# A change to a kernel

A Trainium2 kernel in raw Bass. Each change is traced through the code before it is run; then its result is given, and at the end why.

## The inputs

From the reference program:

~~~python
kernel_name = 'mk_early_fusion_embed_d1_tok_img256_r4_a2ace6'
~~~

The reference program's inputs, by name, type and shape:

~~~text
x: float32 [8, 64, 64, 64]
x_txt: int32 [8, 128]
L0_tok_Wq: float32 [64, 64]
L0_tok_bq: float32 [64]
L0_tok_Wk: float32 [64, 64]
L0_tok_bk: float32 [64]
L0_tok_Wv: float32 [64, 64]
L0_tok_bv: float32 [64]
L0_tok_Wo: float32 [64, 64]
L0_tok_bo: float32 [64]
L0_txt_shared_embedding: float32 [12504, 64]
L0_txt_hash_weights_table: float32 [25000, 2]
L0_attn_Wf: float32 [64, 512]
L0_attn_Uf: float32 [128, 512]
L0_attn_bf: float32 [512]
L0_attn_Wb: float32 [64, 512]
L0_attn_Ub: float32 [128, 512]
L0_attn_bb: float32 [512]
L0_attn_Wd: float32 [256, 512]
L0_attn_Ud: float32 [128, 512]
L0_attn_bd: float32 [512]
L0_attn_Wo: float32 [128, 64]
L0_attn_bo: float32 [64]
L0_ffn_attention_mask: float32 [8, 1, 1, 1024]
L0_ffn_wr: float32 [64, 1]
L0_ffn_br: float32 [1]
L0_ffn_w1: float32 [64, 256]
L0_ffn_b1: float32 [256]
L0_ffn_w2: float32 [256, 64]
L0_ffn_b2: float32 [64]
~~~

## The kernel

This version passes the check below. Parts that the changes do not touch are left out, as marked.

~~~python
from contextlib import ExitStack
import concourse.bass as bass
from concourse import mybir
F32 = mybir.dt.float32
F16 = mybir.dt.float16
BF16 = mybir.dt.bfloat16
I32 = mybir.dt.int32
ALU = mybir.AluOpType
ACT = mybir.ActivationFunctionType
AX = mybir.AxisListType
B, D, W = 8, 64, 64
GS, NH = 8, 8
T_IMG, T_TXT = (W // GS) ** 2, 128
T = T_IMG + T_TXT
# ... lines 15 to 18 left out
TOK = T * B
CH_T = 16
CC = CH_T * B
CHUNKS = T // CH_T
TXT_CHUNKS = T_TXT // CH_T
IMG_CHUNKS = T_IMG // CH_T
HALF = T // 2
# ... lines 26 to 37 left out
SEED_IDENT = H_SCALE * U_SCALE / SEED_SCALE
Z_ACT = 0.5 / (H_SCALE * U_SCALE)
NEG = -30000.0
ROOT_MAGIC = float(0x5f3759df)
GELU_C, GELU_S = 0.044715, 0.7978845608028654
PA = {}
_at = 0
# ... lines 45 to 51 stand in the diff
PA_STRIP, PA_ENC, PA_DEC = PA["Uf"][0], PA["Ud"][0], PA["bd"][0]
PB = {}
_at = 0
for _name, _n in (("center", 128), ("mean", 128), ("boA", 1), ("w1", 256), ("wr", 128)):
    PB[_name] = (_at, _at + _n)
    _at += _n
# ... lines 58 to 64 left out
BUFS = 4
EARLY = 2
BLOCKS = PAIRS * 4
def build(nc, xg, xt, ids, table, hashw, packa, packb, packc, biasx, maskc, out):
    with ExitStack() as ctx:
        def sb(name, shape, dt=F32):
            return ctx.enter_context(nc.sbuf_tensor(name, shape, dt))
# ... lines 72 to 80 left out
        def A(name, rows=128):
            return ca[0:rows, PA[name][0]:PA[name][1]]
        def Bc(name, rows=D):
            return cb[0:rows, PB[name][0]:PB[name][1]]
        def Cc(name):
            return cc[:, PC[name][0]:PC[name][1]]
        X = sb("X", [128, BUFS, BLOCKS * 128])
# ... lines 88 to 130 left out
        WC = sb("WC", [128, 2 * 512], F16)
# ... lines 132 to 149 left out
        var, var_nh, rstd, rt, ru, three_half = [sb(n, [128, 1]) for n in ("var", "var_nh", "rstd", "rt", "ru", "three_half")]
        xn = sb("xn", [65, CC])
        h2 = sb("h2", [D, CC])
        wrow = sb("wrow", [128, TOK])
        usq = sb("usq", [128, 256])
        uin2 = sb("uin2", [128, 256])
        uth = sb("uth", [128, 256])
# ... lines 157 to 163 stand in the diff
        ones16 = sb("ones16", [HALF, 2], BF16)
        keep = sb("keep", [128, CHUNKS])
        fin = sb("fin", [128, CHUNKS, D])
        zA, zB, p_small, p_a, p_b, p_x0, p_x1, p_t = [psum(n) for n in (
            "zA", "zB", "p_small", "p_a", "p_b", "p_x0", "p_x1", "p_t")]
        p_x = [p_x0, p_x1]
# ... lines 170 to 172 left out
        s_xt = [sem(f"s_xt{i}") for i in range(BUFS)]
        L = {n: [sem(f"s_{n}{d}") for d in range(2)] for n in (
            "zgfi zo gates ogate prod cell osc tanhc ha hfull hb".split())}
        S = {n: sem("s_" + n) for n in (
            "consts qsum q_mm qm k_mm qk score_mm negmax exp rsum pt_mm pt y_mm yrow yt_mm ys_up ys_down o_mm h1 "
            "m2_mm m2 btok ident16 wk wc ua ul bias_hi bias_lo "
# ... lines 179 to 185 stand in the diff
        AHEAD = STRIPS - 2
        STEADY = range(-3, AHEAD)
        UP, DOWN = slice(0, D), slice(D, 128)
        def after(queue, semaphore, count):
            if count > 0:
                queue.wait_ge(semaphore, count)
# ... lines 192 to 197 left out
        def txt_cols(tile, rows, j):
            return tile[rows, T_IMG * B + j * 512:T_IMG * B + j * 512 + 512]
# ... lines 200 to 203 left out
        CENTRE_AT = {EARLY: (19, 20), EARLY + 1: (53, 54)}
        SPREAD_AT = {EARLY: (34, 35), EARLY + 1: (67, 68)}
        def decoder_weights(n):
            net, g, half = n // 8, n % 8 // 2, n % 2
            c = slice(g * 128 + half * 64, g * 128 + half * 64 + 64)
            src = A(("Ud", "Wd0", "Wd1")[net])[:, c]
            at = (2 * 512 if net == 0 else (net - 1) * 512) + c.start
            high, low = (Ua, Ul) if net == 0 else (Wda, Wdl)
            return src, high[:, at:at + 64], low[:, at:at + 64], (2.0 if g == 0 else 1.0) * U_SCALE
        WEIGHT_PIECES = 24
        HIGH_AT, LOW_AT = 84, 90
        tc = [p_x0[:, B * (1 + d):B * (2 + d)] for d in range(2)]
        dec_mul = p_x[0][:, 2 * B:5 * B]
        z_bank = (zA, p_a)
        o_bank = (zB, p_small)
        def third(ap, k):
# ... lines 220 to 235 stand in the diff
            queue.dma_start(out[k0 * CC:k1 * CC, :].rearrange("(k p) d -> p k d", p=128),
                            fin[:, k0:k1, :]).then_inc(S["out"], 16)
        @block.sync
        def _(sp):
            def pixels(n):
                after(sp, S["qsum"], n - BUFS + 1)
                after(sp, S["score_mm"], n - BUFS + 1)
                sp.dma_start(X[:, n % BUFS, :], xg[n]).then_inc(s_xg[n % BUFS], 16)
# ... lines 244 to 272 left out
            sp.wait_ge(S["out"], 16 * CHUNKS // STORE_CHUNKS)
        @block.gpsimd
        def _(pool):
# ... lines 276 to 285 left out
            def mod(val, m):
                rest(val, m)
                h_(pool.tensor_scalar(hm[:, :], val, 0.0, float(m), ALU.is_lt, ALU.mult))
# ... lines 289 to 303 left out
            h_(pool.tensor_scalar(small[:, :], idf[:, :], float(HASH_IC), None, ALU.is_lt))
# ... lines 305 to 313 left out
            def gathers(k0, k1, landed):
                for k in reversed(range(k0, k1)):
                    for h in range(2):
# ... lines 317 to 319 left out
                        ).then_inc(landed, 16)
# ... lines 321 to 323 left out
                    ).then_inc(landed, 16)
            half = TXT_CHUNKS // 2
            def text_sums(n, j):
                c = slice(j * half, j * half + half)
                for h in range(2):
                    pool.tensor_tensor(emb[:, h, c, :], emb[:, h, c, :],
                                       hwt[:, c, h:h + 1].broadcast_to([128, half, D]), ALU.mult).then_inc(S["tmul"], 1)
                pool.wait_ge(S["tmul"], 2 * n + 2)
                pool.tensor_tensor(txt[:, c, :], emb[:, 0, c, :], emb[:, 1, c, :], ALU.add).then_inc(S["txt"], 1)
            def text_centred(n, j):
# ... lines 334 to 337 left out
                pool.tensor_tensor(txtn[:, c, :], txt[:, c, :],
                                   tmean[:, c].rearrange("p (b o) -> p b o", o=1).broadcast_to([128, half, D]),
# ... lines 340 to 352 left out
            pool.memset(ones16[:, :], 1.0).then_inc(S["memset"], 1)
# ... lines 354 to 362 left out
            for r in range(3):
                for m, (o, a, b, op) in enumerate(((tr2, troot, troot, ALU.mult), (tr3, tr2, tv_nh, ALU.mult),
# ... lines 365 to 370 left out
            pool.tensor_scalar(A("bd")[:, 1:4], A("bd")[:, 1:4], SEED_SCALE, None, ALU.mult).then_inc(S["small_w"], 1)
            pool.tensor_scalar(A("bd")[:, 0:1], A("bd")[:, 0:1], 2.0 * SEED_SCALE, None, ALU.mult).then_inc(S["small_w"], 1)
            pool.tensor_scalar(A("Wo"), A("Wo"), 1.0 / H_SCALE, None, ALU.mult).then_inc(S["small_w"], 1)
            for w in ("w2a", "w2b"):
                pool.tensor_scalar(A(w), A(w), 0.5, None, ALU.mult).then_inc(S["small_w"], 1)
# ... lines 376 to 378 left out
            def image_newton(c):
                q, col = c - EARLY, slice(c, c + 1)
                pool.wait_ge(S["iseed"], 4 * q + 4)
                for r in range(3):
                    for m, (o, a, b, op) in enumerate(((irt[:, :], rcol[:, col], rcol[:, col], ALU.mult),
# ... lines 384 to 390 left out
            for r in range(3):
                for m, (o, a, b, op) in enumerate(((ett[:, :], troot[:, early], troot[:, early], ALU.mult),
# ... lines 393 to 397 left out
            image_newton(EARLY + 1)
            def newton(k):
                pool.wait_ge(S["vseed"], k + 1)
                for r in range(3):
                    for m, (o, a, b, op) in enumerate(((rt, rstd, rstd, ALU.mult), (ru, rt, var_nh, ALU.mult),
                                                       (rt, ru, three_half, ALU.add), (rstd, rt, rstd, ALU.mult))):
# ... lines 404 to 413 stand in the diff
                return pe.matmul(o, l, r, start=start, stop=stop, skip_group_check=True)
            def query(n):
                pe.wait_ge(S["qsum"], n + 1)
                after(pe, S["qm"], n)
                mm(p_small[:, 0:32], A("wq"), strip_queries(n)).then_inc(S["q_mm"], 1)
            def query_key(n):
                pe.wait_ge(S["qm"], n + 1)
                after(pe, S["qk"], n)
                mm(p_a[:, :], A("wk"), qm[:, :]).then_inc(S["k_mm"], 1)
            def scores(n):
                pe.wait_ge(S["qk"], n + 1)
                after(pe, S["exp"], n)
                mm(p_b[:, :], mk[:, 0:128], mk[:, 128:640], stop=False)
                for j in range(4):
                    for p in range(PAIRS):
                        r = j * PAIRS + p
                        last = mm(p_b[32 * p:32 * p + 32, j * 128:j * 128 + 128], qk[:, 32 * r:32 * r + 32],
                                  X[:, n % BUFS, r * 128:r * 128 + 128], start=False)
                last.then_inc(S["score_mm"], 1)
            def probs_out(n):
                pe.wait_ge(S["exp"], n + 1)
                after(pe, S["pt"], n)
                for j in range(4):
                    last = pe.transpose(p_t[:, j * 128:j * 128 + 128], prob[:, j * 128:j * 128 + 128], A("ident"))
                last.then_inc(S["pt_mm"], 1)
            def pixel_sums(n):
# ... lines 440 to 442 left out
                for j in range(4):
                    for p in range(PAIRS):
                        r = j * PAIRS + p
                        last = mm(zA[32 * p:32 * p + 32, j * 128:j * 128 + 128],
                                  probT[:, j * 128 + 32 * p:j * 128 + 32 * p + 32], XT[:, n % BUFS, r * 128:r * 128 + 128])
                last.then_inc(S["y_mm"], 1)
            def sums_out(n):
# ... lines 450 to 452 left out
                for j in range(4):
                    last = pe.transpose(p_x0[:, j * 128:j * 128 + 128], yrow[:, j * 128:j * 128 + 128], A("ident"))
                last.then_inc(S["yt_mm"], 1)
            def attn_out(n):
                after(pe, S["h1"], n)
                for e in range(2):
                    mm(zB[0:D, 32 * e:32 * e + 32], A(f"res{e}"), strip_queries(n), start=(e == 0), stop=False)
# ... lines 460 to 463 left out
                for q in range(4):
                    last = mm(zB[0:D, 0:64], M2[:, q * 64:q * 64 + 64], ysb[:, q * 64:q * 64 + 64], start=False)
                last.then_inc(S["o_mm"], 1)
            def last_probs_out(j):
                if j == 0:
                    pe.wait_ge(S["exp"], STRIPS)
                ins = pe.transpose(p_b[:, j * 128:j * 128 + 128], prob[:, j * 128:j * 128 + 128], A("ident"))
                if j == 3:
                    ins.then_inc(S["pt_mm"], 1)
            def last_pixel_sums(j, h):
# ... lines 474 to 477 left out
                for p in range(PAIRS):
                    r = (j * PAIRS + p) * 128 + 64 * h
                    ins = mm(p_b[32 * p:32 * p + 32, j * 128 + 64 * h:j * 128 + 64 * h + 64],
# ... lines 481 to 512 left out
            def value_out_weights():
# ... lines 514 to 516 left out
                mm(p_x1[0:D, 256:257], Cc("wo"), Cc("bv"), start=False).then_inc(S["m2_mm"], 1)
            def centre(c0, c1, o):
                mm(o[:, c0 * CC:c1 * CC], Bc("center"), h1T[:, c0 * CC:c1 * CC]).then_inc(S["cen"], 1)
            def variances(c0, c1, o):
                for k in range(c0, c1):
                    last = mm(o[:, k:k + 1], sqT[:, k * CC:k * CC + CC], Bc("mean")[:, 0:1])
                last.then_inc(S["var"], 1)
            def spread_roots(c0, c1, col, o):
                for k in range(c0, c1):
                    last = mm(o[:, k * CC:k * CC + CC], col[:, k - c0:k - c0 + 1].broadcast_to([128, 128]), A("ident"))
                last.then_inc(S["bc_mm"], 1)
# ... lines 528 to 580 left out
            for k in range(TXT_CHUNKS // 2, TXT_CHUNKS):
                last = text_normal(k, p_t)
            last.then_inc(S["tn_mm"], 1)
            PIXEL_AT = (18, 21, 22, 25, 26, 29, 30, 33)
            def beside(hs):
# ... lines 586 to 612 left out
                for c in LATE:
# ... lines 614 to 625 left out
                    elif hs == CENTRE_AT[c][1] + 3:
                        pe.wait_ge(S["sq"], 2 + q)
                        mm(p_t[:, CC:CC + 1], sqT[:, c * CC:c * CC + CC], Bc("mean")[:, 0:1]).then_inc(S["var"], 1)
# ... lines 629 to 659 left out
            def inputs(d, t, first=False):
                token = t if d == 0 else -t + (T - 2)
                cols = bass.ds(token * B, 2 * B)
                pe.wait_ge(L["gates"][d], t + 1)
                for g in range(4):
# ... lines 665 to 669 left out
                    last = mm(z_pair(g, d), WC[:, w], xc, start=False)
                    if first and g == 2:
                        last.then_inc(L["zgfi"][d], 1)
                    elif first and g == 3:
                        last.then_inc(L["zo"][d], 1)
            def recur(d, net, t, par, h_high=None, h_low=None):
# ... lines 676 to 684 left out
                for g in range(3):
                    last = low(g)
                last.then_inc(L["zgfi"][d], 1)
# ... lines 688 to 690 left out
            def enc_body(c, ahead, extra=None):
                for u in range(CH_T):
# ... lines 693 to 704 left out
                    if extra is not None:
                        extra(2 * CH_T * c + 2 * u + 1)
# ... lines 707 to 721 left out
            with pe.Fori(BESIDE_CHUNKS, CHUNKS - 1) as c:
                enc_body(c, True)
            enc_body(CHUNKS - 1, False)
# ... lines 725 to 732 left out
            for g in range(4):
                for d in range(2):
                    c = slice(d * 512 + g * 128, d * 512 + g * 128 + 128)
                    for part, state in ((Wda, ha), (Wdl, ha), (Wda, hb)):
                        last = mm(p_t[:, 8 * g:8 * g + 8], part[:, c], state[d][:, :],
                                  start=(g == 0 and d == 0 and part is Wda and state is ha))
            last.then_inc(S["lat"], 1)
            pe.wait_ge(S["zcs"], 2)
            def mlp(u, k):
                if u == 1:
                    pe.wait_ge(L["hfull"][0], CH_T * k + (T + CH_T))
                    mm(p_t[0:D, 0:CC], A("Wo"), hist[:, :]).then_inc(S["f_mm"], 1)
                elif u == 2:
                    pe.wait_ge(S["h2"], k + 1)
                    mm(p_small[:, 0:CC], Bc("center"), h2[:, :]).then_inc(S["fcen"], 1)
                elif u == 4:
                    pe.wait_ge(S["fsq"], k + 1)
                    mm(p_a[:, 0:1], sq[:, :], Bc("mean")[:, 0:1]).then_inc(S["fvar"], 1)
                elif u == 7:
                    pe.wait_ge(S["newton"], 12 * k + 12)
                    mm(p_a[:, CC:2 * CC], rstd[:, :].broadcast_to([128, 128]), A("ident")).then_inc(S["fbc"], 1)
                elif u in (8, 9):
                    h = u - 8
                    pe.wait_ge(S["xn"], k + 1)
                    mm(p_b[:, h * 128:h * 128 + 128], Bc("w1", 65)[:, h * 128:h * 128 + 128], xn[:, :]).then_inc(S["u_mm"], 1)
                elif u == 10:
                    mm(p_a[:, 256:256 + CC], Bc("wr", 65), xn[:, :]).then_inc(S["r_mm"], 1)
                elif u == 13:
                    pe.wait_ge(S["ug"], k + 1)
                    mm(p_x1[:, 0:CC], A("w2a"), ug[:, 0:128], stop=False)
                elif u == 14:
                    mm(p_x1[:, 0:CC], A("w2b"), ug[:, 128:256], start=False).then_inc(S["y2_mm"], 1)
                elif u == CH_T:
                    pe.wait_ge(S["bt"], k + 1)
                    pe.wait_ge(S["at"], k + 1)
                    pe.transpose(p_x1[:, CC:2 * CC], parts[:, :], A("ident")).then_inc(S["ab_mm"], 1)
            def dec_body(k, behind, extra={}):
                for u in range(CH_T):
                    seed(lambda part: zcs[part][:, :], k * CH_T + (T + u))
                    if behind:
                        mlp(u, k - 1)
                    if u in extra:
                        extra[u]()
                    recur(0, 2, k * CH_T + (T + u), 0, dec_ha, dec_hb)
# ... lines 777 to 804 stand in the diff
            def query_key(n):
                act.wait_ge(S["k_mm"], n + 1)
                after(act, S["score_mm"], n)
                act.copy(qk[:, :], p_a[:, :]).then_inc(S["qk"], 1)
            def exps(n):
                act.wait_ge(S["negmax"], n + 1)
                after(act, S["pt_mm"], n)
                after(act, S["rsum"], n - 1)
                for j in range(4):
                    c = j * 128
                    last = act.activation(prob[:, c:c + 128], p_b[:, c:c + 128], ACT.Exp, bias=negmax[:, j:j + 1],
                                          accum_out=esum[:, n % 2, j:j + 1])
                last.then_inc(S["exp"], 1)
            def probs(n):
                act.wait_ge(S["pt_mm"], n + 1)
                after(act, S["y_mm"], n)
                act.copy(probT[:, :], p_t[:, :]).then_inc(S["pt"], 1)
            def sums(n):
# ... lines 823 to 825 left out
                for j in range(4):
                    last = act.activation(yrow[:, j * 128:j * 128 + 128], zA[:, j * 128:j * 128 + 128], ACT.Copy,
                                          scale=rsum[:, n % 2, j:j + 1])
                last.then_inc(S["yrow"], 1)
            def sums_up(n):
                act.wait_ge(S["yt_mm"], n + 1)
                after(act, S["o_mm"], n)
                for half in range(2):
                    last = act.copy(ysb[half * D:half * D + D, :].rearrange("c (q e n) -> c e q n", q=4, e=2)[:, 0, :, :],
                                    p_x0[UP, :].rearrange("c (n m) -> c m n", m=16)[:, 4 * half:4 * half + 4, :])
                last.then_inc(S["ys_up"], 1)
            def scaled(dst, src, n, scale, done):
                act.activation(g_block(dst, n), g_block(src, n), ACT.Copy, scale=2.0 * scale).then_inc(done, 1)
                act.activation(fio_blocks(dst, n), fio_blocks(src, n), ACT.Copy, scale=scale).then_inc(done, 1)
# ... lines 840 to 893 left out
            act.activation(ident16[:, :], A("ident"), ACT.Copy, scale=SEED_IDENT).then_inc(S["ident16"], 1)
# ... lines 895 to 922 left out
            act.activation(txt_cols(XK, slice(0, 128), 1), p_t[:, :], ACT.Copy, scale=X_SCALE).then_inc(S["xk_txt"], 1)
# ... lines 924 to 926 left out
            def beside(hs):
# ... lines 928 to 965 left out
                for c in LATE:
                    q = c - EARLY
                    if hs == CENTRE_AT[c][1] + (0 if q == 0 else 1):
                        act.wait_ge(S["cen"], 2 + q)
                        act.activation(sqT[:, c * CC:c * CC + CC], p_t[0:D, 0:CC], ACT.Square).then_inc(S["sq"], 1)
                    elif hs == SPREAD_AT[c][1] + 1:
                        act.wait_ge(S["bc_mm"], 2 + q)
                        act.copy(spread[:, c * CC:c * CC + CC], p_t[:, 256:256 + CC]).then_inc(S["spread"], 1)
                    elif hs in range(SPREAD_AT[c][1] + 4, SPREAD_AT[c][1] + 6):
# ... lines 975 to 977 left out
                        at = c * CC + h * 64
# ... lines 979 to 1002 left out
            def mlp(u, k):
                if u == 2:
                    act.wait_ge(S["fcen"], k + 1)
                    act.activation(sq[:, :], p_small[0:D, 0:CC], ACT.Square).then_inc(S["fsq"], 1)
                    act.copy(cen[:, :], p_small[0:D, 0:CC]).then_inc(S["cenc"], 1)
                elif u == 9:
                    act.wait_ge(S["u_mm"], 2 * k + 2)
                    act.activation(usq[:, :], p_b[:, 0:256], ACT.Square, scale=GELU_C ** 0.5).then_inc(S["usq"], 1)
                elif u == 11:
                    act.wait_ge(S["uin2"], k + 1)
                    act.activation(uth[:, :], uin2[:, :], ACT.Tanh, scale=GELU_S).then_inc(S["uth"], 1)
                elif u == 12:
                    act.wait_ge(S["r_mm"], k + 1)
                    act.copy(wrow[:, bass.ds(k * CC, CC)], p_a[:, 256:256 + CC]).then_inc(S["wrow"], 1)
                elif u == 15:
                    act.wait_ge(S["ab_mm"], k + 1)
                    act.copy(ab[:, bass.ds(k * 128, 128)], p_x1[:, CC:2 * CC]).then_inc(S["ab"], 1)
            def dec_body(k, behind):
                for u in range(CH_T):
                    step(0, k * CH_T + (T + u), u % 2, 0, dec_tc)
                    if behind:
                        mlp(u, k - 1)
# ... lines 1025 to 1032 left out
        def _(v):
            def group_sums(n):
                v.wait_ge(s_xg[n % BUFS], 16 * (n // BUFS + 1))
                for g in range(2):
                    last = v.tensor_reduce(
# ... lines 1038 to 1040 left out
                last.then_inc(S["qsum"], 1)
# ... lines 1042 to 1057 left out
            def sums_down(n):
                v.wait_ge(S["yt_mm"], n + 1)
                after(v, S["o_mm"], n)
                for half in range(2):
                    last = v.tensor_copy(
                        ysb[half * D:half * D + D, :].rearrange("c (q e n) -> c e q n", q=4, e=2)[:, 1, :, :],
                        p_x0[DOWN, :].rearrange("c (n m) -> c m n", m=16)[:, 8 + 4 * half:12 + 4 * half, :])
                last.then_inc(S["ys_down"], 1)
            def tokens(n):
                v.wait_ge(S["o_mm"], n + 1)
                for e in range(2):
                    last = v.tensor_scalar(
# ... lines 1070 to 1072 left out
                last.then_inc(S["h1"], 1)
# ... lines 1074 to 1118 left out
            def late_root(c, m):
                col, q = slice(c, c + 1), c - EARLY
                if m == 0:
                    v.wait_ge(S["var"], 2 + q)
                    v.tensor_scalar(vcol[:, col], p_t[:, CC:CC + 1], EPS, None, ALU.add).then_inc(S["iseed"], 1)
                elif m == 1:
                    v.tensor_scalar(vhalf[:, col], p_t[:, CC:CC + 1], EPS, -0.5, ALU.add, ALU.mult).then_inc(S["iseed"], 1)
# ... lines 1126 to 1146 left out
            def text_low(k, h0, h1, o):
                at, m = (IMG_CHUNKS + k) * CC, k % 4 * CC
# ... lines 1149 to 1171 left out
            v.tensor_scalar(bq64[:, :], A("bq"), float(GS * GS), None, ALU.mult).then_inc(S["consts"], 1)
            v.tensor_scalar(hms[:, :], A("headmask"), float(D // NH) ** -0.5 / (GS * GS), None, ALU.mult).then_inc(S["consts"], 1)
# ... lines 1174 to 1219 left out
            def beside(hs):
# ... lines 1221 to 1257 left out
                for c in LATE:
                    q, var_at, at = c - EARLY, CENTRE_AT[c][1] + 3, SPREAD_AT[c][1]
# ... lines 1260 to 1301 left out
            def enc_body(c, ahead, extra=None):
                for u in range(CH_T):
                    t, par = c * CH_T + u, u % 2
# ... lines 1305 to 1309 left out
                    if extra is not None:
                        extra(2 * CH_T * c + 2 * u)
                    state_high(1, t, H[1][:, :])
                    if ahead or u < CH_T - 1:
                        products(0, c * CH_T + (u + 1), 1 - par)
                    state_low(1, t, H[1][:, :])
                    if ahead or u < CH_T - 1:
                        cell(0, c * CH_T + (u + 1), 1 - par)
                        scaled_o(0, c * CH_T + (u + 1), 1 - par)
                    if extra is not None:
                        extra(2 * CH_T * c + 2 * u + 1)
# ... lines 1321 to 1325 left out
            with v.Fori(BESIDE_CHUNKS, CHUNKS - 1) as c:
                enc_body(c, True)
            enc_body(CHUNKS - 1, False)
            v.wait_ge(S["lat"], 1)
            v.scalar_tensor_tensor(zc[:, :].rearrange("p (g b) -> p g b", g=4), p_t[:, 0:32].rearrange("p (g b) -> p g b", g=4),
                                   SEED_SCALE / (H_SCALE * U_SCALE),
                                   A("bd").rearrange("p (g o) -> p g o", o=1).broadcast_to([128, 4, B]), ALU.mult,
                                   ALU.add).then_inc(S["zc"], 1)
            v.memset(G[0][:, 0, 0, :], 0.0).then_inc(S["zc"], 1)
            v.memset(dec_ha, 0.0).then_inc(S["zc"], 1)
            v.memset(dec_out[:, :], 0.0).then_inc(S["zc"], 1)
            v.memset(third(dec_sub[:, :], 0), -0.5 * H_SCALE).then_inc(S["zc"], 1)
            v.memset(third(dec_sub[:, :], 1), -0.5 * H_SCALE).then_inc(S["zc"], 1)
            v.memset(dec_mul, 0.0).then_inc(S["zc"], 1)
            v.wait_ge(S["zc"], 7)
# ... lines 1341 to 1346 stand in the diff
                    v.scalar_tensor_tensor(h2[:, :], p_t[0:D, 0:CC], Bc("boA"), h1T[:, bass.ds(k * CC, CC)], ALU.add,
                                           ALU.add).then_inc(S["h2"], 1)
                elif u == 3:
                    v.wait_ge(S["fvar"], k + 1)
                    v.tensor_scalar(var[:, :], p_a[:, 0:1], EPS, None, ALU.add).then_inc(S["varp"], 1)
                    v.tensor_scalar(var_nh[:, :], p_a[:, 0:1], EPS, -0.5, ALU.add, ALU.mult)
                    v.wait_ge(S["varp"], 2 * k + 1)
                    v.tensor_scalar(ru[:, :].bitcast(I32), var[:, :].bitcast(I32), 1, None,
                                    ALU.logical_shift_right).then_inc(S["varp"], 1)
                    v.wait_ge(S["varp"], 2 * k + 2)
                    v.tensor_scalar(rstd[:, :].bitcast(I32), ru[:, :].bitcast(I32), -1.0, ROOT_MAGIC, ALU.mult,
                                    ALU.add).then_inc(S["vseed"], 1)
                elif u == 6:
                    v.wait_ge(S["fbc"], k + 1)
                    v.wait_ge(S["cenc"], k + 1)
                    v.tensor_tensor(xn[0:D, :], p_a[0:D, CC:2 * CC], cen[:, :], ALU.mult).then_inc(S["xn"], 1)
                elif u == 7:
                    v.wait_ge(S["xn"], k + 1)
                    v.tensor_tensor(parts[0:D, :], h2[:, :], xn[0:D, :], ALU.add).then_inc(S["at"], 1)
                elif u == 10:
                    v.wait_ge(S["usq"], k + 1)
                    v.scalar_tensor_tensor(uin2[:, :], usq[:, :], 1.0, p_b[:, 0:256], ALU.add, ALU.mult).then_inc(S["uin2"], 1)
                elif u == 11:
                    v.wait_ge(S["uth"], k + 1)
                    v.scalar_tensor_tensor(ug[:, :], uth[:, :], 1.0, p_b[:, 0:256], ALU.add, ALU.mult).then_inc(S["ug"], 1)
                elif u == 14:
                    v.wait_ge(S["y2_mm"], k + 1)
                    v.wait_ge(S["wrow"], k + 1)
                    v.scalar_tensor_tensor(parts[D:128, :], p_x1[D:128, 0:CC], A("b2")[D:128, :],
                                           wrow[D:128, bass.ds(k * CC, CC)], ALU.add, ALU.mult).then_inc(S["bt"], 1)
            def dec_body(k, behind, extra=None):
                for u in range(CH_T):
                    t, h_out = k * CH_T + (T + u), H[0][:, :] if u == 0 else hist[:, u * B:u * B + B]
                    products(0, t, u % 2)
                    scaled_o(0, t, u % 2, dec_o)
                    cell(0, t, u % 2)
                    decoder_state(t)
                    decoder_full(h_out)
                    if behind:
                        mlp(u, k - 1)
                    if u == 1:
# ... lines 1388 to 1405 stand in the diff
                elif u == 10:
                    compare(equal[0], 0, 0, ALU.is_equal, mid, HALF).then_inc(S["equal"], 1)
                elif u in (12, 13):
                    h = u - 12
                    compare(beats[0][0], 0, 0, ALU.is_lt, mid * h, mid * (h + 1)).then_inc(S["beats"], 1)
                elif u in (14, 15):
# ... lines 1412 to 1435 stand in the diff
    import numpy as np
    import concourse.bacc as bacc
    from concourse.bass_utils import run_bass_kernel_spmd
    f = np.float32
    inp = {k: np.asarray(v) for k, v in inputs.items()}
    pa, pb = np.zeros((128, PA_N), f), np.zeros((65, PB_N), f)
    def put(name, val):
        val = np.asarray(val, f)
        pa[:val.shape[0], PA[name][0]:PA[name][1]] = val
    def putb(name, val):
        val = np.asarray(val, f)
        pb[:val.shape[0], PB[name][0]:PB[name][1]] = val
    def diagonal(m):
        z = np.zeros((128, 128), f)
# ... lines 1450 to 1452 left out
    def gates(m):
        m = m.reshape(m.shape[0], 4, HID)
        return np.concatenate([m[:, k] for k in (2, 1, 0, 3)], axis=1)
    def twice(v):
        return np.concatenate([v, v])[:, None]
    eye = np.eye(128, dtype=f)
    put("ident", eye)
    put("wq", diagonal(inp["L0_tok_Wq"].T))
    put("wk", diagonal(inp["L0_tok_Wk"]))
    pc = np.zeros((D, PC_N), f)
    def putc(name, val):
        pc[:, PC[name][0]:PC[name][1]] = np.asarray(val, f)
    wo = np.asarray(inp["L0_tok_Wo"].T, f)
    woh = np.zeros((D, NH, D), f)
# ... lines 1467 to 1473 left out
    for e in range(2):
        res = np.zeros((128, D), f)
        res[64 * e:64 * e + 64] = np.eye(D, dtype=f) / (GS * GS)
        put(f"res{e}", res)
    q, c = np.arange(128)[:, None], np.arange(16)[None]
    put("headmask", (q // 64 == c // 8) & (q % 64 // 8 == c % 8))
    group, row, pix = np.arange(2)[:, None], np.arange(128)[None], np.arange(512)[None]
    maskc = np.concatenate([np.where(row // 16 % 2 == group, 1.0, 0.0), np.where(pix % 16 // 8 == group, 0.0, NEG)],
                           axis=1).astype(np.float16)
    put("bq", twice(inp["L0_tok_bq"]))
    for n in "fbd":
        put("U" + n, gates(inp["L0_attn_U" + n]))
    wd = gates(inp["L0_attn_Wd"])
    put("Wd0", wd[:HID])
    put("Wd1", wd[HID:])
    put("bd", gates(inp["L0_attn_bd"][None]).reshape(4, HID).T)
    put("Wo", inp["L0_attn_Wo"])
# ... lines 1491 to 1496 stand in the diff
    put("b2", twice(inp["L0_ffn_b2"]))
    wx = np.concatenate([gates(inp["L0_attn_" + n]) for n in ("Wf", "Wb")], axis=1)
    bx = np.concatenate([gates(inp["L0_attn_" + n][None]) for n in ("bf", "bb")], axis=1)
    put("Wx2", np.concatenate([wx, wx]))
    putb("w1", np.concatenate([inp["L0_ffn_w1"], inp["L0_ffn_b1"][None]]))
    putb("wr", np.repeat(np.concatenate([inp["L0_ffn_wr"], inp["L0_ffn_br"][None]]), 128, axis=1))
    x = inp["x"].astype(f).reshape(PAIRS, 2, D, STRIPS, GS, 4, 16)
    arrays = {
        "xg": np.ascontiguousarray(x.transpose(3, 1, 2, 5, 0, 4, 6)).reshape(STRIPS, 128, BLOCKS * 128),
        "xt": np.ascontiguousarray(x.transpose(3, 4, 6, 5, 0, 1, 2)).reshape(STRIPS, 128, BLOCKS * 128),
        "ids": np.ascontiguousarray(inp["x_txt"].T.reshape(TXT_CHUNKS, CC).T),
        "table": np.ascontiguousarray(inp["L0_txt_shared_embedding"]),
        "hashw": np.ascontiguousarray(inp["L0_txt_hash_weights_table"]),
        "packa": pa, "packb": pb, "packc": pc, "biasx": np.ascontiguousarray(bx), "maskc": maskc,
# ... lines 1511 to 1517 left out
    return np.ascontiguousarray(got.transpose(1, 0, 2))
~~~

## The check

Each version is built for the chip and then run in the instruction-level simulator with its race detector on. The run must end, and the outputs must be finite and agree with the reference within bounds. A version can fail by a data race, a semaphore race, a deadlock, NaN or inf, wrong values, a read of memory that it has not written, or a refusal by the build. The simulator fills memory that was never written with NaN and refuses most reads of bytes that still belong to an earlier tile.

## Change 1, to the kernel above

~~~diff
--- before.py
+++ after.py
@@ -45,7 +45,7 @@
 for _name, _n in (("ident", 128), ("wq", 128), ("wk", 128), ("headmask", 16), ("bq", 1), ("res0", D), ("res1", D),
                   ("Uf", 512), ("Ub", 512), ("Wx2", 1024),
                   ("Ud", 512), ("Wd0", 512), ("Wd1", 512), ("bd", 4), ("Wo", D), ("w2a", 128), ("w2b", 128), ("b2", 1),
-                  ("before", HALF)):
+                  ("before", HALF), ("place", CH_T), ("chunk", CHUNKS // 2)):
     PA[_name] = (_at, _at + _n)
     _at += _n
 PA_N = _at
@@ -157,7 +157,11 @@
         ug = sb("ug", [128, 256])
         parts = sb("parts", [128, CC])
         ab = sb("ab", [128, CHUNKS * 128])
-        wcol = sb("wcol", [HALF, 2 * B])
+        wcol = sb("wcol", [HALF, 3 * B])
+        ahead = sb("ahead", [HALF, 2, CH_T, B], BF16)
+        behind_of = sb("behind_of", [HALF, 2, B])
+        spread_out = sb("spread_out", [HALF, 2, CH_T, B], BF16)
+        chunk16 = sb("chunk16", [HALF, CHUNKS // 2], BF16)
         beats = [[sb(f"beats{j}{i}", [HALF, HALF * B], BF16) for i in range(2)] for j in range(2)]
         equal = [sb(f"equal{j}", [HALF, HALF * B], BF16) for j in range(2)]
         tie = [sb(f"tie{j}", [HALF, HALF * B], BF16) for j in range(2)]
@@ -179,7 +183,7 @@
             "cen sq var root bc_mm xs xk_img x_img xk_txt x_txt hash hidx gath_late gath_early txt tt_mm tt_copy small_w memset "
             "tmul tsum tmean tcen tsq tssq tvar tnewton txtn tn_mm spread first_h ud_hi ud_lo lat zc zcs "
             "iseed inewton eseed enewton esq f_mm h2 fcen fsq cenc fvar varp vseed newton fbc xn "
-            "r_mm wrow u_mm usq uin2 uth ug y2_mm bt at ab_mm ab wc_mm wcol equal beats pool_beats rank keep fin out"
+            "r_mm wrow u_mm usq uin2 uth ug y2_mm bt at ab_mm ab wc_mm wcol equal beats lead chunk16 tail_root rank keep fin out"
         ).split()}
         block = ctx.enter_context(nc.Block())
         TEXT_NEWTON = 12
@@ -220,16 +224,16 @@
             return ap.rearrange("p (b k) -> p b k", k=3)[:, :, k]
         dec_o, dec_tc = third(dec_mul, 1), third(dec_mul, 2)
         dec_ha, dec_hb = third(dec_sub[:, :], 2), third(dec_out[:, :], 2)
-        def own(i):
-            return wrow[0:HALF, i * HALF * B:(i + 1) * HALF * B].rearrange("p (t b) -> p t b", b=B)
-        def rival(j, n):
-            return wcol[:, 8 * j:8 * j + 8].rearrange("p (o b) -> p o b", o=1).broadcast_to([HALF, n, B])
-        def tb(ap):
-            return ap[:, :].rearrange("p (t b) -> p t b", b=B)
-        def earlier(lo, hi):
-            return A("before", HALF)[:, lo:hi].rearrange("p (t o) -> p t o", o=1).broadcast_to([HALF, hi - lo, B])
+        def own(i, rows=HALF):
+            return wrow[0:rows, i * HALF * B:(i + 1) * HALF * B].rearrange("p (t b) -> p t b", b=B)
+        def rival(j, n, rows=HALF):
+            return wcol[0:rows, 8 * j:8 * j + 8].rearrange("p (o b) -> p o b", o=1).broadcast_to([rows, n, B])
+        def tb(ap, rows=HALF):
+            return ap[0:rows, :].rearrange("p (t b) -> p t b", b=B)
+        def earlier(lo, hi, rows=HALF):
+            return A("before", rows)[:, lo:hi].rearrange("p (t o) -> p t o", o=1).broadcast_to([rows, hi - lo, B])
         STORE_CHUNKS = 3
-        BEATS = 7
+        OLD = HALF - CH_T
         def store(queue, c):
             k0, k1 = STORE_CHUNKS * c, STORE_CHUNKS * (c + 1)
             queue.wait_ge(S["fin"], k1)
@@ -404,10 +408,8 @@
                         if 4 * r + m > 0:
                             pool.wait_ge(S["newton"], k * 12 + (4 * r + m))
                         pool.tensor_tensor(o[:, :], a[:, :], b[:, :], op).then_inc(S["newton"], 1)
-            with pool.Fori(0, CHUNKS) as k:
+            with pool.Fori(0, CHUNKS - 1) as k:
                 newton(k)
-            pool.wait_ge(S["equal"], 3)
-            pool.tensor_tensor(tb(tie[1]), tb(equal[1]), earlier(0, HALF), ALU.mult).then_inc(S["pool_beats"], 1)
         @block.tensor
         def _(pe):
             def mm(o, l, r, start=True, stop=True):
@@ -777,28 +779,44 @@
                 if behind:
                     mlp(CH_T, k - 1)
             rivals = wrow[0:1, :].rearrange("p (h t b) -> p h t b", h=2, b=B)
-            def rival_weights(hf):
-                pe.wait_ge(S["wrow"], CHUNKS // 2 * (hf + 1))
+            def rival_weights(j, hf, landed, rows):
+                pe.wait_ge(S["wrow"], landed)
                 for b in range(B):
-                    last = pe.transpose(p_t[0:HALF, 256 + 8 * hf + b:256 + 8 * hf + b + 1], rivals[:, hf, :, b],
+                    last = pe.transpose(p_t[0:rows, 256 + 8 * j + b:256 + 8 * j + b + 1], rivals[:, hf, 0:rows, b],
                                         A("ident", 1)[:, 0:1])
                 last.then_inc(S["wc_mm"], 1)
             dec_body(0, False)
             with pe.Fori(1, CHUNKS - 1) as k:
                 dec_body(k, True)
-            dec_body(CHUNKS - 1, True, {4: lambda: rival_weights(0)})
+            dec_body(CHUNKS - 1, True, {4: lambda: rival_weights(0, 0, CHUNKS // 2, HALF),
+                                        14: lambda: rival_weights(1, 1, CHUNKS - 1, OLD)})
             pe.wait_ge(L["hb"][0], 2 * T + 1)
-            for u in range(CH_T + 1):
+            for u in range(17):
+                if u == 7:
+                    pe.wait_ge(S["cenc"], CHUNKS)
+                    pe.wait_ge(S["beats"], 6)
+                    for k in range(CHUNKS // 2):
+                        rows = (HALF, HALF, OLD)
+                        c = k * CC
+                        for m, part in enumerate((beats[0][0], tie[0], beats[1][0])):
+                            mm(p_small[:, k:k + 1], part[0:rows[m], c:c + CC], ones16[0:rows[m], 0:1],
+                               start=(k == 0 and m == 0))
                 mlp(u, CHUNKS - 1)
                 if u == 10:
-                    rival_weights(1)
-            pe.wait_ge(S["ab"], CHUNKS)
-            pe.wait_ge(S["beats"], BEATS)
-            pe.wait_ge(S["pool_beats"], 1)
-            for k in range(CHUNKS):
-                ih, c = k // (CHUNKS // 2), (k % (CHUNKS // 2)) * CC
-                for m, part in enumerate((beats[0][ih], beats[1][ih], tie[ih])):
-                    last = mm(p_small[:, k:k + 1], part[:, c:c + CC], ones16[:, 0:1], start=(k == 0 and m == 0))
+                    rival_weights(2, 1, CHUNKS, HALF)
+                    pe.wait_ge(S["beats"], 11)
+                    for k in range(CHUNKS // 2, CHUNKS - 1):
+                        c = k % (CHUNKS // 2) * CC
+                        for part, rows in ((beats[0][1], HALF), (beats[1][1], OLD), (tie[1], OLD)):
+                            mm(p_small[:, k:k + 1], part[0:rows, c:c + CC], ones16[0:rows, 0:1], start=False)
+            pe.wait_ge(S["chunk16"], 1)
+            pe.wait_ge(S["beats"], 15)
+            mm(p_small[:, 0:CHUNKS // 2], spread_out[:, 0, :, :].rearrange("p t b -> p (t b)"), chunk16[:, :], start=False)
+            mm(p_small[:, CHUNKS // 2:CHUNKS - 1], spread_out[:, 1, :, :].rearrange("p t b -> p (t b)"),
+               chunk16[:, 0:CHUNKS // 2 - 1], start=False)
+            c = (CHUNKS // 2 - 1) * CC
+            for part in (beats[0][1], beats[1][1], tie[1]):
+                last = mm(p_small[:, CHUNKS - 1:CHUNKS], part[:, c:c + CC], ones16[:, 0:1], start=False)
             last.then_inc(S["rank"], 1)
         @block.scalar
         def _(act):
@@ -1341,6 +1359,8 @@
             v.tensor_copy(zcs[0][:, :], zc[:, :]).then_inc(S["zcs"], 1)
             v.wait_ge(S["zcs"], 1)
             v.tensor_tensor(zcs[1][:, :], zc[:, :], zcs[0][:, :], ALU.subtract).then_inc(S["zcs"], 1)
+            v.memset(wcol[:, 0:2 * B], 0.0)
+            v.tensor_copy(chunk16[:, :], A("chunk", HALF)).then_inc(S["chunk16"], 1)
             def mlp(u, k):
                 if u == 0:
                     v.wait_ge(S["f_mm"], k + 1)
@@ -1388,18 +1408,19 @@
                         v.tensor_copy(hist[:, 0:B], H[0][:, :]).then_inc(S["first_h"], 1)
                     if extra is not None:
                         extra(u)
-            def rival_columns(hf):
-                v.wait_ge(S["wc_mm"], hf + 1)
-                v.tensor_copy(wcol[:, 8 * hf:8 * hf + 8], p_t[0:HALF, 256 + 8 * hf:256 + 8 * hf + 8]).then_inc(S["wcol"], 1)
-            def compare(dst, i, j, op, lo=0, hi=HALF):
-                return v.tensor_tensor(tb(dst)[:, lo:hi, :], own(i)[:, lo:hi, :],
-                                       rival(j, hi - lo), op)
-            def ties(j, lo=0, hi=HALF):
-                return v.tensor_tensor(tb(tie[j])[:, lo:hi, :], tb(equal[j])[:, lo:hi, :], earlier(lo, hi), ALU.mult)
+            def rival_columns(j, rows):
+                v.wait_ge(S["wc_mm"], j + 1)
+                v.tensor_copy(wcol[0:rows, 8 * j:8 * j + 8], p_t[0:rows, 256 + 8 * j:264 + 8 * j]).then_inc(S["wcol"], 1)
+            def compare(dst, i, j, op, lo=0, hi=HALF, rows=HALF):
+                return v.tensor_tensor(tb(dst, rows)[:, lo:hi, :], own(i, rows)[:, lo:hi, :],
+                                       rival(j, hi - lo, rows), op)
+            def ties(j, lo=0, hi=HALF, rows=HALF):
+                return v.tensor_tensor(tb(tie[j], rows)[:, lo:hi, :], tb(equal[j], rows)[:, lo:hi, :], earlier(lo, hi, rows),
+                                       ALU.mult)
             def first_half_ranks(u):
                 mid = HALF // 2
                 if u == 4:
-                    rival_columns(0)
+                    rival_columns(0, HALF)
                 elif u == 5:
                     v.wait_ge(S["wcol"], 1)
                     compare(equal[0], 0, 0, ALU.is_equal, 0, mid).then_inc(S["equal"], 1)
@@ -1412,24 +1433,71 @@
                     h = u - 14
                     v.wait_ge(S["equal"], 2)
                     ties(0, mid * h, mid * (h + 1)).then_inc(S["beats"], 1)
+                    if h == 1:
+                        rival_columns(1, OLD)
             dec_body(0, False)
             with v.Fori(1, CHUNKS - 1) as k:
                 dec_body(k, True)
             dec_body(CHUNKS - 1, True, first_half_ranks)
-            for u in range(CH_T):
-                mlp(u, CHUNKS - 1)
-                if u == 11:
-                    rival_columns(1)
-                    v.wait_ge(S["wcol"], 2)
-                    compare(equal[1], 1, 1, ALU.is_equal).then_inc(S["equal"], 1)
-            compare(beats[0][1], 1, 0, ALU.is_le).then_inc(S["beats"], 1)
-            compare(beats[1][1], 1, 1, ALU.is_lt).then_inc(S["beats"], 1)
-            compare(beats[1][0], 0, 1, ALU.is_lt).then_inc(S["beats"], 1)
+            last_chunk = CHUNKS - 1
+            mid, old_mid = HALF // 2, OLD // 2
+            v.wait_ge(S["wcol"], 2)
+            compare(beats[1][0], 0, 1, ALU.is_lt, 0, mid, OLD).then_inc(S["beats"], 1)
+            mlp(0, last_chunk)
+            compare(beats[1][0], 0, 1, ALU.is_lt, mid, HALF, OLD).then_inc(S["beats"], 1)
+            compare(beats[0][1], 1, 0, ALU.is_le, 0, OLD).then_inc(S["beats"], 1)
+            mlp(3, last_chunk)
+            for r in range(3):
+                v.wait_ge(S["vseed"], CHUNKS)
+                if r > 0:
+                    v.wait_ge(S["tail_root"], 2 * r)
+                v.scalar_tensor_tensor(rt[:, :], rstd[:, :], rstd[:, 0:1], var_nh[:, :], ALU.mult,
+                                       ALU.mult).then_inc(S["tail_root"], 1)
+                v.wait_ge(S["tail_root"], 2 * r + 1)
+                ins = v.scalar_tensor_tensor(rstd[:, :], rt[:, :], 1.5, rstd[:, :], ALU.add, ALU.mult)
+                if r < 2:
+                    ins.then_inc(S["tail_root"], 1)
+                else:
+                    ins.then_inc(S["newton"], 12)
+            compare(beats[1][1], 1, 1, ALU.is_lt, 0, old_mid, OLD).then_inc(S["beats"], 1)
+            compare(beats[1][1], 1, 1, ALU.is_lt, old_mid, OLD, OLD).then_inc(S["beats"], 1)
+            mlp(6, last_chunk)
+            mlp(7, last_chunk)
+            compare(equal[1], 1, 1, ALU.is_equal, 0, OLD, OLD).then_inc(S["equal"], 1)
+            v.wait_ge(S["equal"], 3)
+            ties(1, 0, old_mid, OLD).then_inc(S["beats"], 1)
+            mlp(10, last_chunk)
+            ties(1, old_mid, OLD, OLD).then_inc(S["beats"], 1)
+            mlp(11, last_chunk)
+            newest = wrow[0:HALF, last_chunk * CC:CHUNKS * CC].rearrange("p (o t b) -> p o t b", o=1, b=B)
+            v.wait_ge(S["wrow"], CHUNKS)
+            compare(beats[0][1], 1, 0, ALU.is_le, OLD, HALF).then_inc(S["beats"], 1)
+            v.tensor_tensor(ahead[:, :, :, :],
+                            wcol[:, 0:2 * B].rearrange("p (j o b) -> p j o b", j=2, o=1).broadcast_to([HALF, 2, CH_T, B]),
+                            newest.broadcast_to([HALF, 2, CH_T, B]), ALU.is_lt).then_inc(S["lead"], 1)
+            rival_columns(2, HALF)
+            v.wait_ge(S["lead"], 1)
+            v.tensor_reduce(behind_of[:, :, :], ahead[:, :, :, :].rearrange("p j t b -> p j b t"), AX.X,
+                            ALU.add).then_inc(S["lead"], 1)
+            v.wait_ge(S["wcol"], 3)
+            compare(beats[1][1], 1, 2, ALU.is_lt, OLD, HALF).then_inc(S["beats"], 1)
+            mlp(14, last_chunk)
+            compare(equal[1], 1, 2, ALU.is_equal, OLD, HALF).then_inc(S["equal"], 1)
+            v.wait_ge(S["lead"], 2)
+            v.tensor_tensor(spread_out[:, :, :, :],
+                            behind_of[:, :, :].rearrange("p j (o b) -> p j o b", o=1).broadcast_to([HALF, 2, CH_T, B]),
+                            A("place", HALF).rearrange("p (j t o) -> p j t o", j=1, o=1).broadcast_to([HALF, 2, CH_T, B]),
+                            ALU.mult).then_inc(S["beats"], 1)
+            v.wait_ge(S["equal"], 4)
+            ties(1, OLD, HALF).then_inc(S["beats"], 1)
             v.wait_ge(S["rank"], 1)
             v.tensor_scalar(keep[:, :], p_small[:, 0:CHUNKS], KEEP - 0.5, None, ALU.is_lt).then_inc(S["keep"], 1)
             v.wait_ge(S["keep"], 1)
             abv = ab[:, :].rearrange("p (k s d) -> p k s d", k=CHUNKS, s=2)
+            v.wait_ge(S["ab"], CHUNKS - 1)
             for k in range(CHUNKS):
+                if k == CHUNKS - 1:
+                    v.wait_ge(S["ab"], CHUNKS)
                 v.scalar_tensor_tensor(fin[:, k, :], abv[:, k, 1, :], keep[:, k:k + 1], abv[:, k, 0, :], ALU.mult,
                                        ALU.add).then_inc(S["fin"], 1)
 def kernel(**inputs):
@@ -1491,6 +1559,9 @@
     put("w2a", np.pad(inp["L0_ffn_w2"][:128], ((0, 0), (D, 0))))
     put("w2b", np.pad(inp["L0_ffn_w2"][128:], ((0, 0), (D, 0))))
     put("before", np.arange(HALF)[:, None] < np.arange(HALF)[None])
+    token = np.arange(HALF)[:, None]
+    put("place", token % CH_T == np.arange(CH_T)[None])
+    put("chunk", token // CH_T == np.arange(CHUNKS // 2)[None])
     putb("center", np.tile(np.eye(D) - 1.0 / D, 2))
     putb("mean", np.full((D, 128), 1.0 / D))
     putb("boA", inp["L0_attn_bo"][:, None])
~~~

### Trace

1. Hunks in order.
- PA gains "place" (16 columns) and "chunk" (6).
- wcol grows to 24 columns. New: ahead, behind_of, spread_out, chunk16.
- Semaphore pool_beats goes; lead, chunk16 and tail_root come.
- own, rival, tb and earlier take rows; OLD = 96 - 16 = 80.
- Pool: 11 newton trips, and its tie product is removed.
- PE: rival_weights(j, hf, landed, rows) is called at u=4 and u=14 of the last dec_body and at tail u=10. Rank matmuls into p_small are split into three groups.
- DVE: memset of wcol, copy to chunk16, rival_columns(1, OLD) at u=15, and a hand-ordered tail with its own Newton steps.
- Host: place and chunk are filled.

2. Constants: T=192, CHUNKS=12, CC=128, HALF=96. Host fill: "place" is [96,16], one where p%16==t. "chunk" is [96,6], one where p//16==k. `put` writes rows 0:96, and A("place", HALF) and A("chunk", HALF) read those rows.

3. Is the arithmetic of the newest chunk right? ahead[p,j,t,b] = wcol[p,8j+b] < newest[t,b]. A later rival beats an older token only when strictly greater, so ties are handled. Reducing over t gives the count, at most 16 and exact in BF16. spread_out keeps it only at t=p%16, and chunk16 selects p//16. The product puts token 16k+t into row t*8+b, column k. Rows 80:96 of column block 1 are zeros from the memset, and `chunk16[:, 0:CHUNKS // 2 - 1]` drops them. Values agree.

4. Counts of beats: u=12..15 give 4, and the two beats[1][0] pieces give 6. PE at tail u=7 waits 6 and reads beats[0][0], tie[0] and beats[1][0] rows 0:80. Then beats[0][1] 0:80 gives 7, beats[1][1] 9, ties 11. PE waits 11 and reads columns 0:640 = 80*8. Then 12, 13, spread_out 14, ties 15; PE waits 15. equal reaches 2, 3, 4, with waits at 2, 3, 4. All beats increments come from DVE, a strict FIFO. These counts match.

5. p_small: `start=(k == 0 and m == 0)` clears the bank's bits once on all four quadrants. Columns 0..11 then overwrite on first touch and add afterwards. The last mlp reader of that bank is the ACT copy into cen, and `pe.wait_ge(S["cenc"], CHUNKS)` stands before the start. The u=7 position follows the centring matmul of u=2, so nothing overwrites the ranks afterwards.

6. Newton: Pool does k=0..10, reaching 132. DVE adds 12 for 144, and PE waits 12*11+12=144. Could DVE's 12 land early and satisfy a Pool wait? DVE ran mlp(6,10), which waits fbc 11, which PE issues only after newton 132. Pool is therefore finished, and its rt and rstd accesses with it. tail_root goes 1,2,3,4,5 with waits 1,2,3,4,5 between dependent steps. (r*r)*var_nh, then (+1.5)*r, is the same iteration. The Trainium skill's overview page says compute semaphores increment by 1; whether 12 is refused is not shown, so a small risk stays.

7. The removed Pool product had waited on equal 3. DVE now does ties(1,...) in two pieces after `v.wait_ge(S["equal"], 3)` and one after 4. Nothing else waits on pool_beats.

8. Is there a deadlock in the tail? PE u=7 needs beats 6, which DVE gives before mlp(3). DVE mlp(6) needs fbc 12 from PE u=7. PE u=10 issues r_mm, then needs wrow 12. ACT's copy needs r_mm 12, and uth needs uin2 from DVE mlp(10), already free to run. DVE's later `wrow` wait and wc_mm 3 follow. No cycle appears. ACT's tail loop is left out.

9. wrow 11 at PE u=14 covers own(1) for 0:80: DVE's wcol came through wc_mm 2, which follows that wait. Chunk 11 is read only after `v.wait_ge(S["wrow"], CHUNKS)`. New operands have at most four dims, and matmul pairs are BF16 with BF16. Growth in SBUF is near 1.3 KiB; the total cannot be formed.

10. Bank p_t now has a new reader at a new place. Who touches it around the end of the last dec_body? PE at u=14 transposes into p_t[0:80, 264:272]. DVE at u=15 runs, in this order: `decoder_full(h_out)`, mlp(15,10) (nothing), then extra(15): the equal wait, ties, and `rival_columns(1, OLD)`, which reads p_t[0:80, 264:272].

11. What does PE write into p_t next? After dec_body (mlp(CH_T,10) waits on bt and at of chunk 10, given by DVE at u=14 and earlier) comes `pe.wait_ge(L["hb"][0], 2 * T + 1)`. Tail u=1 then waits `L["hfull"][0]` at 16*11+208 = 384 and issues `mm(p_t[0:D, 0:CC], A("Wo"), hist[:, :])`. The 384th hfull belongs to the last token's full state, made before extra(15) in DVE's program. hb's incrementing lines are left out, but recur needs that state and the last one also belongs to decoder_state or decoder_full, ahead of the extra.

12. Does any other wait cover it? PE does not wait on wcol anywhere. The wait on h2, which DVE raises in mlp(0, last_chunk) after rival_columns(1), stands at u=2, one matmul too late. beats 6 stands at u=7. So the Wo matmul (write, quadrants 0 and 1 of bank p_t) and DVE's copy (read, quadrants 0, 1 and 2 of the same bank) have no order between them.

13. Bytes differ: columns 0:128 against 264:272. The Trainium skill's PSUM page says the hazard is per bank × 32-partition quadrant, and that a TensorE write against a VectorE read at disjoint columns still collides. Before the change, the read at u=4 was followed by many recurrence steps before PE's next p_t write, and the u=11 read had no later p_t write. So this pairing is new.

14. The other p_t pairs: rival_weights(1) against DVE's u=4 read is ordered through ten steps of recurrence. rival_weights(2) at tail u=10 comes after waits on h2 and xn, both later than rival_columns(1). Only the u=1 matmul is open.

15. Weighing: values, counts and progress come out right. The fault met first is the unordered pair on bank p_t at the start of the tail. It may not overlap in time on each run, since the ties product sits in front of the read, and a checker that compared only bytes would let it by. Forecast: a data race, a PSUM bank conflict between the Wo matmul and the early rival_columns(1) copy.

Verdict before the run: it fails with a data race (chance of passing: 36 in 100).

### Result

The version failed with a data race.

~~~text
PsumBankConflict: PSUM bank conflict (core 0): PE WRITE(p_t) and the earlier DVE READ(p_t) both use PSUM bank 7, partitions 0-31, and nothing orders them: the earlier instruction is DVE instruction #3770 and engine PE is only synchronized with DVE instructions through #3768.
Prior Instruction I-11053 : DVE TensorCopy wait:S[s_wc_mm]>=2 out=[dt.float32@wcol_set+8:[[24, 80], [1, 8]]] in=[dt.float32@p_t_set+264:[[512, 80], [1, 8]]]  update:S[s_wcol]++1
Current Instruction I-6015 :  PE Matmult wait:S[s_hfull0]>=384 out=[dt.float32@p_t_set:[[512, 64], [1, 128]]] in=[dt.float32@hist_set:[[128, 128], [1, 128]], dt.float32@ca_set+4117:[[4556, 128], [1, 64]]] start_tensor_calc=True stop_tensor_calc=True tile_size=(128, 64) tile_position=(0, 0)  update:S[s_f_mm]++1
~~~

## Trying a fix

Steps 11 to 13 found it: the prior DVE instruction #3770 is `rival_columns(1, OLD)`, and the current PE `Matmult`, waiting on hfull0 384, is `A("Wo")`. PE knows DVE only through #3768. PE must wait for the copy's own count, `wcol` 2, before the tail.

~~~diff
--- before.py
+++ after.py
@@ -792,4 +792,5 @@
                                         14: lambda: rival_weights(1, 1, CHUNKS - 1, OLD)})
             pe.wait_ge(L["hb"][0], 2 * T + 1)
+            pe.wait_ge(S["wcol"], 2)
             for u in range(17):
                 if u == 7:
~~~

`wcol` reaches 2 when the copy completes, so the matmul follows its read. No cycle: the copy needs `wc_mm` 2, raised by PE at u=14, and `equal` 2 from DVE itself. The third `wcol` increment follows the first two on DVE, so the wait is not ambiguous. `rival_columns(2, HALF)` has no later PE write to p_t. The unrun tail, with its increment of `newton` by 12 and new DVE patterns, may still hide a second fault. Chance of passing: 83 in 100.

The patched version passed the check.

The run confirms the order and that the tail, with its increment of `newton` by 12, goes through the check; the patched version was not run on a chip. The patch cures the fault and keeps the whole change, giving up the overlap of the Wo matmul with the copy and the `ties` product before it. "PE must wait for the copy's own count" is too narrow: a wait for `beats` 5 would also cover the copy.

## Why change 1 failed

The rule that decides is on the Trainium skill's PSUM page: engines conflict per bank and 32-partition quadrant, disjoint columns included. On a chip, the page reports an error and, in most cases, wrong data for the reader when such accesses overlap; whether these two overlap there was not tested.

The trace in hindsight. Steps 10 to 12 decided it, and step 13 chose the right hazard rule, bank and quadrant.

Step 9 is false in "Growth in SBUF is near 1.3 KiB": 32+512+64+512+12+88 = 1220 bytes per partition, about 1.2 KiB. Nothing rests on it.

Step 11 leaned on left-out lines for what raises hfull and hb; the message confirms that the 384 wait leaves the copy uncovered. Step 8 left ACT's tail unseen. Step 6's doubt about the increment of 12, the SBUF total and the tail's progress are settled for build and simulator by the patched version, not for a chip.

To carry over. When a PSUM read is added or moved, find the accesses of the other engines to that bank and those quadrants, before and after it, and check that waits, direct or through another engine, order each of them against the read. A semaphore raised earlier in the same step than the read does not cover it. Compare bank and quadrant, not columns.
